# A change to a kernel

A Trainium2 kernel in raw Bass. Each change is traced through the code before it is run; then its result is given, and at the end why.

## The kernel

This version passes the check below.

~~~python
from contextlib import ExitStack
import concourse.bass as bass
import numpy as np
from concourse import mybir
F32 = mybir.dt.float32
F32R = mybir.dt.float32r
I32 = mybir.dt.int32
ALU = mybir.AluOpType
ACT = mybir.ActivationFunctionType
AX_X = mybir.AxisListType.X
P = 128
F = 512
FC = F // P
N = 512
T = N // P
M = 20
L = 11
H = 16
DH = F // H
D = 2
H4 = P // DH
HG = H // H4
GD = HG * D
BLK = H4 * M
S = GD * BLK
SH = S // 2
SC = S // P
G2 = HG // 2
GE = FC * G2
LG = 3
WR = 3
NEG = -9000000000000000.0
SCALE = 1.0 / np.sqrt(DH)
def build(nc, B, a, out):
    KV = B * M
    RC = 2 * B
    RQ = RC + 2
    VB_ROWS = (P // M) * M
    v_chunks = [(r, min(VB_ROWS, KV - r)) for r in range(0, KV, VB_ROWS)]
    with ExitStack() as ctx:
        def sb(name, shape, dt=F32, stack=ctx):
            return stack.enter_context(nc.sbuf_tensor(name, shape, dt))
        def sem(name):
            return ctx.enter_context(nc.semaphore(name))
        gen = ctx.enter_context(nc.psum_tensor("gen", [P, 2, 512], F32))
        aff = ctx.enter_context(nc.psum_tensor("aff", [P, 2, 2, 512], F32))
        tp = ctx.enter_context(nc.psum_tensor("tp", [P, 2, 512], F32))
        w1h, w1l = sb("w1h", [P, FC, F], F32R), sb("w1l", [P, FC, F], F32R)
        wq = sb("wq", [P, HG, D, F])
        ident = sb("ident", [P, P])
        pmask = sb("pmask", [P, HG, 2, H4])
        wb = sb("wb", [P, L + 1])
        onehot = sb("onehot", [RQ, B])
        thr = sb("thr", [RQ, 2])
        ones34 = sb("ones34", [P, RQ])
        qb = sb("qb", [RQ, F], F32R)
        qsel = sb("qsel", [RQ, N], F32R)
        bosum = sb("bosum", [P, HG])
        x = [sb(f"x{s}", [P, FC, N]) for s in range(2)]
        bd = sb("bd", [P, GD, 2, H4, M])
        msk = sb("msk", [P, T, D, M, L], I32)
        prod = sb("prod", [P, T, D * M, L])
        vb = sb("vb", [P, T, D, M])
        cond = sb("cond", [P, T, D, M])
        neg = sb("neg", [P, T, D, M])
        bx = sb("bx", [P, T, D, M])
        cb = sb("cb", [P, S])
        khc = sb("khc", [P, 2, GD, M])
        vc = sb("vc", [P, SC, 2, DH])
        mx = sb("mx", [P, T, GD * H4])
        ssum = sb("ssum", [P, T, GD * H4])
        rcp = sb("rcp", [P, T, GD * H4])
        xs = sb("xs", [P, 2, N])
        xh, xl = sb("xh", [P, FC, N], F32R), sb("xl", [P, FC, N], F32R)
        def slots(*held):
            made = {}
            for k in range(max(len(h) for h in held)):
                with ExitStack() as own:
                    for n, h in enumerate(held):
                        name, shape, dt = h[min(k, len(h) - 1)]
                        made.setdefault(name, sb(name if k < len(h) else f"{name}_held{k}", shape, dt, own))
            return made
        weights, feats = [P, FC, D, F], [P, FC, KV]
        pro = slots(
            [("wself", [P, 2, FC, F], F32)],
            [("kvx", feats, F32), ("kvl", feats, F32R)],
            [("qhi", [RQ, F], F32R)],
            [("bqd", [P, GD, GD * H4], F32)],
            [("wkT", weights, F32), ("wkl", weights, F32R)],
            [("wkh", weights, F32R)],
            [("sfkvh", feats, F32R)],
            [("kvq", [RQ, B, M], F32R)],
            [("c4", [GD * H4, B, M], F32)],
            [("q4", [P, FC, RQ], F32)],
            [("woT", weights, F32), ("wol", weights, F32R)],
            [("rows", [1, FC * D * F], F32), ("woh", weights, F32R)],
            [("sfkvl", feats, F32R)],
            [("kvh", feats, F32R)],
            [("bkc", [P, GD], F32)],
            [("bo", [P, D, HG], F32)])
        wkT, wkh, wkl, woT, woh, wol = (pro[n] for n in ("wkT", "wkh", "wkl", "woT", "woh", "wol"))
        kvx, kvh, kvl, kvq, sfkvh, sfkvl = (pro[n] for n in ("kvx", "kvh", "kvl", "kvq", "sfkvh", "sfkvl"))
        qhi, bqd, c4, q4, rows, bkc, bo = (pro[n] for n in ("qhi", "bqd", "c4", "q4", "rows", "bkc", "bo"))
        w1raw, w2T = pro["wself"][:, 0], pro["wself"][:, 1]
        kh = pro["wself"][:].rearrange("p w c f -> p (w c f)")[:, 0:B * GD * M].rearrange("p (b g m) -> p b g m", b=B, g=GD)
        vsb = x[1][:].rearrange("p c n -> p (c n)").rearrange("p (g h t e) -> p g h t e", g=GD, h=H4, t=2)
        sfh, sfl = sb("sfh", [P, FC, N], F32R), sb("sfl", [P, FC, N], F32R)
        sff = [sb("sff0", [P, FC, N])]
        gh, gl = sb("gh", [P, FC, 2, S], F32R), sb("gl", [P, FC, 2, S], F32R)
        z = sb("z", [P, T, S])
        sff.append(sb("sff1", [P, FC, N]))
        wth, wtl = sb("wth", [P, WR, N], F32R), sb("wtl", [P, WR, N], F32R)
        vbh, vbl = sb("vbh", [P, HG, 2, H4, DH], F32R), sb("vbl", [P, HG, 2, H4, DH], F32R)
        kh_dram = nc.dram_tensor("kh_scratch", (P, B * GD * M), F32, kind="Internal").ap()
        c_dram = nc.dram_tensor("c_scratch", (B, S), F32, kind="Internal").ap()
        v_dram = nc.dram_tensor("v_scratch", (B, S, 2 * DH), F32, kind="Internal").ap()
        s_small, s_q4, s_w1, s_w2, s_kvx = sem("small_in"), sem("q4_in"), sem("w1_in"), sem("w2_in"), sem("kvx_in")
        s_wk, s_wo, s_wq = sem("wk_in"), sem("wo_in"), sem("wq_in")
        s_zero, s_w1h, s_w1l, s_kvh, s_kvl = sem("zeroed"), sem("w1_high"), sem("w1_low"), sem("kvx_high"), sem("kvx_low")
        s_wkh, s_wkl, s_woh, s_wol = sem("wk_high"), sem("wk_low"), sem("wo_high"), sem("wo_low")
        s_q, s_qhi, s_qb, s_kvs, s_kvq = sem("q_ready"), sem("q_high"), sem("qb_done"), sem("kv_sums"), sem("kv_sel")
        s_sfk, s_sfkh, s_sfkl = sem("kv_feat"), sem("kv_feat_high"), sem("kv_feat_low")
        s_kp, s_k, s_cp, s_c4 = sem("k_ready"), sem("k_done"), sem("bqk_ready"), sem("bqk_done")
        s_vp, s_vhi, s_vlo, s_bo = sem("v_ready"), sem("v_high_done"), sem("v_low_done"), sem("bout_sum")
        s_cst, s_vst = sem("bqk_stored"), sem("v_stored")
        s_xin = [[sem(f"x{s}_in{c}") for c in range(FC)] for s in range(2)]
        s_out = [sem("out_stored0"), sem("out_stored1")]
        s_mskin, s_khin, s_cin, s_vin = sem("mask_in"), sem("kh_in"), sem("bqk_in"), sem("v_in")
        s_xh, s_xl, s_xl2, s_xs = (sem("x_high_done"), sem("x_low_done"), sem("x_low_done2"),
                                   sem("x_sums"))
        s_rs, s_nz = sem("rowsum_ready"), sem("qsel_done")
        s_sf, s_sff, s_sfl = sem("sf_ready"), sem("sf_full_done"), sem("sf_low_done")
        s_bd = sem("k_blocks_done")
        s_g, s_gh, s_gl = sem("g_ready"), sem("g_high_done"), sem("g_low_done")
        s_aff, s_z, s_mx = sem("scores_ready"), sem("z_done"), sem("max_done")
        s_sub, s_exp, s_sum, s_rcp, s_w = (sem("shifted"), sem("exp_done"), sem("sum_done"),
                                           sem("recip_done"), sem("weights_done"))
        s_tp, s_wth, s_wtl = sem("transposed"), sem("wt_high_done"), sem("wt_low_done")
        s_vb, s_pv, s_u, s_relu, s_y = (sem("v_blocks_done"), sem("attn_ready"), sem("sum_sf_done"),
                                        sem("relu_done"), sem("out_done"))
        s_prod, s_vred, s_cond, s_neg, s_mk, s_bx = (sem("label_prod"), sem("label_sum"), sem("cond_done"),
                                                     sem("neg_done"), sem("label_bias_done"), sem("bias_done"))
        block = ctx.enter_context(nc.Block())
        SMALL = 8
        RS, SF, PV = (1 + 2 * FC, 0), (2 + 2 * FC, 1), (1 + FC, 2 + 3 * FC)
        def bank(use):
            return use % 2
        def g_part(g, f, k):
            return g[:, f].rearrange("p b (g e) -> p g b e", g=HG)[:, 2 * k:2 * k + 2]
        def g_bank(k):
            return aff[:, k, :, 0:SH].rearrange("p g (b e) -> p g b e", b=2)
        def batches(eng, body):
            if B > 2:
                with eng.Fori(0, B // 2 - 1) as i:
                    for par in range(2):
                        body(i * 2 + par, par, i, 2)
            body(B - 2, 0, B // 2 - 1, 1)
            body(B - 1, 1, B // 2 - 1, 0)
        @block.sync
        def _(sp):
            def load_x(b, slot, c):
                sp.dma_start(x[slot][:, c, :], a["x"][bass.ds(b, 1), :, c].rearrange("o p n -> p (o n)")).then_inc(s_xin[slot][c], 16)
            def load_mask(b):
                sp.dma_start(msk[:].rearrange("p t d m l -> p t (d m l)"),
                             a["mask"][bass.ds(b, 1)].rearrange("o t p e -> p (o t) e")).then_inc(s_mskin, 16)
            def load_k(pair):
                sp.dma_start(khc[:].rearrange("p b g m -> p (b g m)"),
                             kh_dram[:, bass.ds(pair * (2 * GD * M), 2 * GD * M)]).then_inc(s_khin, 16)
            def load_c(b):
                sp.dma_start(cb[:], c_dram[bass.ds(b, 1)].to_broadcast([P, S])).then_inc(s_cin, 16)
            def load_v(b):
                sp.dma_start(vc[:].rearrange("p c t g -> p c (t g)"),
                             v_dram[bass.ds(b, 1)].rearrange("o (c p) e -> p (o c) e", p=P)).then_inc(s_vin, 16)
            sp.dma_start(w2T, a["w2T"]).then_inc(s_w2, 16)
            sp.dma_start(q4[:], a["q4"]).then_inc(s_q4, 16)
            sp.dma_start(rows[:, 0:RQ + F], a["rows"]).then_inc(s_q4, 16)
            sp.dma_start(w1raw, a["w1T"]).then_inc(s_w1, 16)
            sp.dma_start(kvx[:], a["kvx"]).then_inc(s_kvx, 16)
            for dst, src in ((thr, "thr"), (ones34, "ones34"), (onehot, "onehot"), (bkc, "bkc"), (bqd, "bqd"), (wb, "wb"),
                             (pmask, "pmask"), (bo, "bo")):
                sp.dma_start(dst[:], a[src]).then_inc(s_small, 16)
            sp.dma_start(wkT[:], a["wkT"]).then_inc(s_wk, 16)
            for c in range(FC):
                load_x(0, 0, c)
            sp.dma_start(woT[:], a["woT"]).then_inc(s_wo, 16)
            sp.dma_start(wq[:], a["wq"]).then_inc(s_wq, 16)
            sp.dma_start(ident[:], a["ident"]).then_inc(s_wq, 16)
            load_mask(0)
            sp.wait_ge(s_k, GD)
            half = B * GD * M // 2
            for s in range(2):
                sp.dma_start(kh_dram[:, s * half:(s + 1) * half],
                             kh.rearrange("p b g m -> p (b g m)")[:, s * half:(s + 1) * half]).then_inc(s_out[s], 16)
            for s in range(2):
                sp.wait_ge(s_out[s], 16)
            load_k(0)
            sp.wait_ge(s_c4, 1)
            sp.dma_start(c_dram.rearrange("b (g m) -> g b m", g=GD * H4), c4[:]).then_inc(s_cst, 16)
            sp.wait_ge(s_cst, 16)
            load_c(0)
            v_rows = v_dram.rearrange("b (i m) e -> b m i e", m=M)
            for c, (r, nr) in enumerate(v_chunks):
                sp.wait_ge(s_vlo, D * (c + 1))
                for i in range(nr // M):
                    sp.dma_start(v_rows[r // M + i], vsb[i * M:(i + 1) * M].rearrange("p g h t e -> p (g h) (t e)")).then_inc(s_vst, 16)
            sp.wait_ge(s_mk, 1)
            load_mask(1)
            sp.wait_ge(s_vst, 16 * B)
            for c in range(FC):
                load_x(1, 1, c)
            load_v(0)
            def batch(b, slot, i, ahead):
                if ahead == 2 and slot == 0:
                    sp.wait_ge(s_bd, i + 1)
                    load_k(i + 1)
                if ahead >= 1:
                    sp.wait_ge(s_bx, b * T + T)
                    load_c(b + 1)
                if ahead >= 2:
                    sp.wait_ge(s_mk, b + 2)
                    load_mask(b + 2)
                if ahead >= 1:
                    sp.wait_ge(s_vb, b + 1)
                    load_v(b + 1)
                for j in range(HG):
                    sp.wait_ge(s_y, b * HG + (j + 1))
                    sp.dma_start(out[bass.ds(b, 1), :, j].rearrange("o p n -> p (o n)"), sff[slot][:, j, :]).then_inc(s_out[slot], 16)
                    if ahead >= 2:
                        load_x(b + 2, slot, j)
                if ahead < 2:
                    sp.wait_ge(s_out[slot], i * (16 * HG) + 16 * HG + 16)
            batches(sp, batch)
        @block.tensor
        def _(pe):
            def query():
                pe.wait_ge(s_q4, 32)
                pe.wait_ge(s_w2, 16)
                for c in range(FC):
                    nc.tensor.matmul(gen[0:RQ, 0, :], q4[:, c, :], w2T[:, c, :], start=(c == 0), stop=False)
                nc.tensor.matmul(gen[0:RQ, 0, :], rows[:, 0:RQ], rows[:, RQ:RQ + F], start=False, stop=True).then_inc(s_q, 1)
            def key_self_feat():
                pe.wait_ge(s_small, 16 * SMALL)
                pe.wait_ge(s_kvx, 16)
                for c in range(FC):
                    mm = nc.tensor.matmul(gen[0:RQ, 1, 0:KV], ones34[:], kvx[:, c, :], start=(c == 0), stop=(c == FC - 1))
                mm.then_inc(s_kvs, 1)
                pe.wait_ge(s_kvl, 1)
                for f in range(FC):
                    cols = slice(f * P, (f + 1) * P)
                    for c in range(FC):
                        if f == 0:
                            pe.wait_ge(s_w1l, c + 1)
                        parts(aff[:, f // 2, f % 2, 0:KV], (w1h[:, c, cols], w1l[:, c, cols]), (kvh[:, c, :], kvl[:, c, :]), c == 0, False)
                pe.wait_ge(s_qb, 1)
                pe.wait_ge(s_kvq, 1)
                for f in range(FC):
                    nc.tensor.matmul(aff[:, f // 2, f % 2, 0:KV], qb[:, f * P:(f + 1) * P], kvq[:].rearrange("r b m -> r (b m)"),
                                     start=False, stop=True).then_inc(s_sfk, 1)
            def keys():
                pe.wait_ge(s_sfkl, FC)
                for g in range(GD):
                    if g >= 2:
                        pe.wait_ge(s_k, g - 1)
                    cols = slice((g // D) * P, (g // D + 1) * P)
                    for c in range(FC):
                        if g == 0:
                            pe.wait_ge(s_wkl, c + 1)
                        mm = parts(gen[:, g % 2, 0:KV], (wkh[:, c, g % D, cols], wkl[:, c, g % D, cols]),
                                   (sfkvh[:, c, :], sfkvl[:, c, :]), c == 0, c == FC - 1)
                    mm.then_inc(s_kp, 1)
                pe.wait_ge(s_k, GD)
                for g in range(GD):
                    mm = nc.tensor.matmul(aff[0:GD * H4, 0, 0, 0:KV].rearrange("h (b m) -> h b m", m=M), bqd[:, g, :], kh[:, :, g, :],
                                          start=(g == 0), stop=(g == GD - 1))
                mm.then_inc(s_cp, 1)
            def values(c):
                r, nr = v_chunks[c]
                for d in range(D):
                    n = c * D + d
                    if n >= 2:
                        pe.wait_ge(s_vlo, n - 1)
                    for f in range(FC):
                        if n == 0:
                            pe.wait_ge(s_wol, f + 1)
                        mm = parts(tp[0:nr, d, :], (sfkvh[:, f, r:r + nr], sfkvl[:, f, r:r + nr]), (woh[:, f, d, :], wol[:, f, d, :]),
                                   f == 0, f == FC - 1)
                    mm.then_inc(s_vp, 1)
            def parts(acc, lhs, rhs, first, last):
                (lh, ll), (rh, rl) = lhs, rhs
                nc.tensor.matmul(acc, lh, rh, start=first, stop=False)
                nc.tensor.matmul(acc, lh, rl, start=False, stop=False)
                return nc.tensor.matmul(acc, ll, rh, start=False, stop=last)
            def row_sums(n, odd):
                pe.wait_ge(s_xs, n * 2 + 2)
                nc.tensor.matmul(gen[0:RQ, bank(RS[odd]), :], ones34[:], xs[:, 0, :], start=True, stop=True).then_inc(s_rs, 1)
            def self_feat(n, odd, f):
                if f >= 2:
                    pe.wait_ge(s_sfl, n * FC + (f - 1))
                if f == 1:
                    pe.wait_ge(s_nz, n + 1)
                acc = gen[:, bank(SF[odd] + f), :]
                cols = slice(f * P, (f + 1) * P)
                for c in range(FC):
                    if f == 0:
                        if c < FC // 2:
                            pe.wait_ge(s_xl, n * (FC // 2) + (c + 1))
                        else:
                            pe.wait_ge(s_xl2, n * (FC // 2) + (c - FC // 2 + 1))
                    parts(acc, (w1h[:, c, cols], w1l[:, c, cols]), (xh[:, c, :], xl[:, c, :]), c == 0, False)
                if f == 0:
                    pe.wait_ge(s_nz, n + 1)
                nc.tensor.matmul(acc, qb[:, cols], qsel[:], start=False, stop=True).then_inc(s_sf, 1)
            def key_products(pair, f, first=False):
                if f == 0:
                    pe.wait_ge(s_bd, pair + 1)
                    if not first:
                        pe.wait_ge(s_z, pair * (2 * T))
                for hg in range(HG):
                    if f > 0 and hg % 2 == 0:
                        pe.wait_ge(s_gl, pair * GE + (f - 1) * G2 + (hg // 2 + 1))
                    for d in range(D):
                        mm = nc.tensor.matmul(aff[:, hg // 2, hg % 2, 0:SH].rearrange("p (b d e) -> p b d e", b=2, d=D)[:, :, d],
                                              wq[:, hg, d, f * P:(f + 1) * P], bd[:, hg * D + d].rearrange("p b h m -> p b (h m)"),
                                              start=True, stop=True)
                    if hg % 2 == 1:
                        mm.then_inc(s_g, 1)
            def scores(b, slot, pair, tiles):
                pe.wait_ge(s_sfl, b * FC + FC)
                pe.wait_ge(s_gl, pair * GE + GE)
                for t in tiles:
                    if t >= 2:
                        pe.wait_ge(s_z, b * T + (t - 1))
                    for f in range(FC):
                        sh, sl = sfh[:, f, t * P:(t + 1) * P], sfl[:, f, t * P:(t + 1) * P]
                        for i, (s, g) in enumerate(((sh, gh), (sh, gl), (sl, gh))):
                            for half in range(2):
                                mm = nc.tensor.matmul(aff[:, t % 2, half, 0:SH], s, g[:, f, slot, half * SH:(half + 1) * SH],
                                                      start=(f == 0 and i == 0), stop=(f == FC - 1 and i == 2))
                    mm.then_inc(s_aff, 1)
            def transposes(b, slot, c):
                if c == 0:
                    pe.wait_ge(s_w, b * T + T)
                if c >= 2:
                    pe.wait_ge(s_wtl, b * SC + (c - 1))
                for t in range(T):
                    mm = nc.tensor.transpose(tp[:, (slot * SC + c) % 2, t * P:(t + 1) * P], z[:, t, c * P:(c + 1) * P], ident[:])
                mm.then_inc(s_tp, 1)
            def attend(b, slot, j, ahead):
                if j == 0:
                    pe.wait_ge(s_vb, b + 1)
                if j < 2 and ahead >= 1:
                    pe.wait_ge(s_sfl, (b + 1) * FC + (FC - 1 + j))
                if j >= 2:
                    pe.wait_ge(s_u, b * HG + (j - 1))
                pe.wait_ge(s_wtl, b * SC + (j + 2))
                for k in range(2):
                    mm = parts(gen[:, bank(PV[slot] + j), :],
                               (vbh[:, j, k].rearrange("p h g -> p (h g)"), vbl[:, j, k].rearrange("p h g -> p (h g)")),
                               (wth[:, (j + k) % WR, :], wtl[:, (j + k) % WR, :]), k == 0, k == 1)
                mm.then_inc(s_pv, 1)
            query()
            key_self_feat()
            keys()
            values(0)
            pe.wait_ge(s_wq, 32)
            row_sums(0, 0)
            self_feat(0, 0, 0)
            self_feat(0, 0, 1)
            values(1)
            self_feat(0, 0, 2)
            key_products(0, 0, True)
            key_products(0, 1, True)
            for c in range(2, len(v_chunks)):
                values(c)
            self_feat(0, 0, 3)
            key_products(0, 2, True)
            key_products(0, 3, True)
            def batch(b, slot, i, ahead):
                n, odd = b + 1, 1 - slot
                next_g = ahead >= 1 and slot == 1
                scores(b, slot, i, range(T - 1))
                if ahead >= 1:
                    row_sums(n, odd)
                scores(b, slot, i, range(T - 1, T))
                if ahead >= 1:
                    for f in range(FC - 1):
                        self_feat(n, odd, f)
                if next_g:
                    key_products(i + 1, 0)
                transposes(b, slot, 0)
                transposes(b, slot, 1)
                if ahead >= 1:
                    self_feat(n, odd, FC - 1)
                if next_g:
                    key_products(i + 1, 1)
                transposes(b, slot, 2)
                transposes(b, slot, 3)
                for j in range(HG):
                    attend(b, slot, j, ahead)
                    if next_g and j < 2:
                        key_products(i + 1, j + 2)
                    if j + 4 < SC:
                        transposes(b, slot, j + 4)
            batches(pe, batch)
        @block.scalar
        def _(act):
            def x_high(n, slot, i, c):
                act.wait_ge(s_xin[slot][c], i * 16 + 16)
                nc.scalar.activation(xh[:, c, :], x[slot][:, c, :], ACT.Copy).then_inc(s_xh, 1)
            def labels(n, some):
                for l in some:
                    last = nc.scalar.activation(prod[:, :, :, l], msk[:, :, :, :, l].rearrange("p t d m -> p t (d m)"), ACT.Copy, scale=wb[:, l:l + 1])
                last.then_inc(s_prod, 1)
            def evict_sf(n, slot, f):
                act.wait_ge(s_sf, n * FC + (f + 1))
                src = gen[:, bank(SF[slot] + f), :]
                nc.scalar.activation(sfh[:, f, :], src, ACT.Copy)
                nc.scalar.activation(sff[slot][:, f, :], src, ACT.Identity, bias=bosum[:, f:f + 1]).then_inc(s_sff, 1)
            def k_blocks(pair):
                act.wait_ge(s_khin, pair * 16 + 16)
                for h in range(H4):
                    r = slice(h * DH, (h + 1) * DH)
                    last = nc.scalar.activation(bd[r, :, :, h, :], khc[r].rearrange("p b g m -> p g b m"), ACT.Copy)
                last.then_inc(s_bd, 1)
            def evict_g(pair, f):
                for k in range(G2):
                    act.wait_ge(s_g, pair * GE + f * G2 + (k + 1))
                    nc.scalar.activation(g_part(gh, f, k), g_bank(k), ACT.Copy).then_inc(s_gh, 1)
            def evict_wt(b, slot, c):
                act.wait_ge(s_tp, b * SC + (c + 1))
                if c >= WR:
                    act.wait_ge(s_pv, b * HG + (c - WR + 1))
                nc.scalar.activation(wth[:, c % WR, :], tp[:, (slot * SC + c) % 2, :], ACT.Copy).then_inc(s_wth, 1)
            def relu(b, slot, j):
                act.wait_ge(s_u, b * HG + (j + 1))
                nc.scalar.activation(sff[slot][:, j, :], sff[slot][:, j, :], ACT.Relu).then_inc(s_relu, 1)
            def value_high(c):
                r, nr = v_chunks[c]
                for d in range(D):
                    act.wait_ge(s_vp, c * D + d + 1)
                    if c > 0 and d == 0:
                        act.wait_ge(s_vst, 16 * (r // M))
                    vv = vsb[0:nr].rearrange("p (g d) h t e -> p d g h t e", d=D)
                    for g in range(HG):
                        hi = nc.scalar.activation(vv[:, d, g, :, 0, :].bitcast(F32R),
                                                  tp[0:nr, d, g * P:(g + 1) * P].rearrange("p (h e) -> p h e", h=H4), ACT.Copy)
                    hi.then_inc(s_vhi, 1)
            act.wait_ge(s_w1, 16)
            for c in range(FC):
                nc.scalar.activation(w1h[:, c], w1raw[:, c], ACT.Copy).then_inc(s_w1h, 1)
            act.wait_ge(s_kvx, 16)
            nc.scalar.activation(kvh[:], kvx[:], ACT.Copy).then_inc(s_kvh, 1)
            act.wait_ge(s_wk, 16)
            for c in range(FC):
                nc.scalar.activation(wkh[:, c], wkT[:, c], ACT.Copy).then_inc(s_wkh, 1)
            for f in range(FC):
                act.wait_ge(s_sfk, f + 1)
                nc.scalar.activation(sfkvh[:, f, :], aff[:, f // 2, f % 2, 0:KV], ACT.Copy).then_inc(s_sfkh, 1)
            for c in range(FC):
                x_high(0, 0, 0, c)
            act.wait_ge(s_wo, 16)
            for c in range(FC):
                nc.scalar.activation(woh[:, c], woT[:, c], ACT.Copy).then_inc(s_woh, 1)
            act.wait_ge(s_cp, 1)
            nc.scalar.activation(c4[:].rearrange("h b m -> h (b m)"), aff[0:GD * H4, 0, 0, 0:KV], ACT.Copy).then_inc(s_c4, 1)
            value_high(0)
            act.wait_ge(s_zero, 1)
            k_blocks(0)
            act.wait_ge(s_mskin, 16)
            for g in range(LG):
                labels(0, range(g, L, LG))
            act.wait_ge(s_bo, 1)
            for s in range(2):
                act.wait_ge(s_out[s], 16)
            evict_sf(0, 0, 0)
            evict_sf(0, 0, 1)
            value_high(1)
            evict_sf(0, 0, 2)
            evict_g(0, 0)
            evict_g(0, 1)
            for c in range(2, len(v_chunks)):
                value_high(c)
            evict_sf(0, 0, 3)
            evict_g(0, 2)
            evict_g(0, 3)
            def batch(b, slot, i, ahead):
                n, other = b + 1, 1 - slot
                if ahead >= 1:
                    act.wait_ge(s_sf, b * FC + FC)
                    for c in range(FC):
                        x_high(n, other, i + slot, c)
                for t in range(T):
                    if ahead >= 1 and t == T - 1:
                        act.wait_ge(s_out[other], (i + slot) * (16 * HG) + 16)
                        evict_sf(n, other, 0)
                    act.wait_ge(s_sub, b * T + (t + 1))
                    nc.scalar.activation(z[:, t, :], z[:, t, :], ACT.Exp).then_inc(s_exp, 1)
                    if ahead >= 1 and t < LG:
                        if t == 0:
                            act.wait_ge(s_mskin, n * 16 + 16)
                            act.wait_ge(s_vred, b * D + D)
                        labels(n, range(t, L, LG))
                if ahead >= 1:
                    evict_sf(n, other, 1)
                    if slot == 1:
                        k_blocks(i + 1)
                    evict_sf(n, other, 2)
                next_g = ahead >= 1 and slot == 1
                if next_g:
                    evict_g(i + 1, 0)
                evict_wt(b, slot, 0)
                evict_wt(b, slot, 1)
                if ahead >= 1:
                    evict_sf(n, other, FC - 1)
                if next_g:
                    evict_g(i + 1, 1)
                evict_wt(b, slot, 2)
                for j in range(HG):
                    if j + WR < SC:
                        evict_wt(b, slot, j + WR)
                    if next_g and j < 2:
                        evict_g(i + 1, j + 2)
                    relu(b, slot, j)
            batches(act, batch)
        @block.vector
        def _(dve):
            def select(n, slot):
                dve.wait_ge(s_rs, n + 1)
                nc.vector.tensor_scalar(qsel[:], gen[0:RQ, bank(RS[slot]), :], thr[:, 0:1], onehot[:, bass.ds(n, 1)],
                                        ALU.not_equal, ALU.mult).then_inc(s_nz, 1)
            def x_low(n, slot):
                for c in range(FC // 2, FC):
                    dve.wait_ge(s_xh, n * FC + (c + 1))
                    nc.vector.tensor_tensor(xl[:, c, :], x[slot][:, c, :], xh[:, c, :].bitcast(F32), ALU.subtract).then_inc(s_xl2, 1)
            def x_sums(n, slot):
                dve.wait_ge(s_xh, n * FC + FC)
                nc.vector.tensor_tensor(xs[:], x[slot][:, 0:2], x[slot][:, 2:4], ALU.add).then_inc(s_xs, 1)
                dve.wait_ge(s_xs, n * 2 + 1)
                nc.vector.tensor_tensor(xs[:, 0], xs[:, 0], xs[:, 1], ALU.add).then_inc(s_xs, 1)
            def sf_low(n, slot, f):
                dve.wait_ge(s_sff, n * FC + (f + 1))
                nc.vector.tensor_tensor(sfl[:, f, :], gen[:, bank(SF[slot] + f), :], sfh[:, f, :].bitcast(F32),
                                        ALU.subtract).then_inc(s_sfl, 1)
            def g_low(pair, f):
                for k in range(G2):
                    dve.wait_ge(s_gh, pair * GE + f * G2 + (k + 1))
                    nc.vector.tensor_tensor(g_part(gl, f, k), g_bank(k), g_part(gh, f, k).bitcast(F32), ALU.subtract).then_inc(s_gl, 1)
            def wt_low(b, slot, c):
                dve.wait_ge(s_wth, b * SC + (c + 1))
                nc.vector.tensor_tensor(wtl[:, c % WR, :], tp[:, (slot * SC + c) % 2, :], wth[:, c % WR, :].bitcast(F32),
                                        ALU.subtract).then_inc(s_wtl, 1)
            def add_sf(b, slot, j):
                dve.wait_ge(s_pv, b * HG + (j + 1))
                nc.vector.tensor_tensor(sff[slot][:, j, :], gen[:, bank(PV[slot] + j), :], sff[slot][:, j, :],
                                        ALU.add).then_inc(s_u, 1)
            def label_sum(n, d):
                if d == 0:
                    dve.wait_ge(s_prod, n * LG + LG)
                nc.vector.tensor_reduce(vb[:, :, d, :], prod[:, :, d * M:(d + 1) * M], AX_X, ALU.add).then_inc(s_vred, 1)
            def label_mask(n):
                dve.wait_ge(s_mskin, n * 16 + 16)
                nc.vector.tensor_reduce(cond[:], msk[:], AX_X, ALU.add).then_inc(s_cond, 1)
                dve.wait_ge(s_cond, n + 1)
                nc.vector.tensor_scalar(neg[:], cond[:], 0.0, NEG, ALU.is_le, ALU.mult).then_inc(s_neg, 1)
            def label_bias(n):
                dve.wait_ge(s_vred, n * D + D)
                dve.wait_ge(s_neg, n + 1)
                nc.vector.scalar_tensor_tensor(bx[:], vb[:], wb[:, L:L + 1], neg[:], ALU.add, ALU.add).then_inc(s_mk, 1)
            def shift(b, t):
                dve.wait_ge(s_aff, b * T + (t + 1))
                dve.wait_ge(s_bx, b * T + (t + 1))
                zt = z[:, t, :].rearrange("p (s e) -> p s e", s=2)
                nc.vector.tensor_tensor(zt, aff[:, t % 2, :, 0:SH], zt, ALU.add).then_inc(s_z, 1)
                dve.wait_ge(s_z, b * T + (t + 1))
                nc.vector.tensor_reduce(mx[:, t, :], z[:, t, :].rearrange("p (g m) -> p g m", m=M), AX_X, ALU.max).then_inc(s_mx, 1)
            def total(b, t):
                dve.wait_ge(s_exp, b * T + (t + 1))
                nc.vector.tensor_reduce(ssum[:, t, :], z[:, t, :].rearrange("p (g m) -> p g m", m=M), AX_X, ALU.add).then_inc(s_sum, 1)
                dve.wait_ge(s_sum, b * T + (t + 1))
                nc.vector.reciprocal(rcp[:, t, :], ssum[:, t, :]).then_inc(s_rcp, 1)
            def value_low(c):
                r, nr = v_chunks[c]
                for d in range(D):
                    dve.wait_ge(s_vhi, c * D + d + 1)
                    vv = vsb[0:nr].rearrange("p (g d) h t e -> p d g h t e", d=D)
                    for g in range(HG):
                        lo = nc.vector.tensor_tensor(vv[:, d, g, :, 1, :], tp[0:nr, d, g * P:(g + 1) * P].rearrange("p (h e) -> p h e", h=H4),
                                                     vv[:, d, g, :, 0, :], ALU.subtract)
                    lo.then_inc(s_vlo, 1)
            def key(g):
                dve.wait_ge(s_kp, g + 1)
                nc.vector.tensor_scalar(kh[:, :, g, :], gen[:, g % 2, 0:KV].rearrange("p (b m) -> p b m", m=M), bkc[:, g:g + 1], float(SCALE),
                                        ALU.add, ALU.mult).then_inc(s_k, 1)
            nc.vector.memset(bd[:], 0.0).then_inc(s_zero, 1)
            for c in range(FC):
                dve.wait_ge(s_w1h, c + 1)
                nc.vector.tensor_tensor(w1l[:, c], w1raw[:, c], w1h[:, c].bitcast(F32), ALU.subtract).then_inc(s_w1l, 1)
            dve.wait_ge(s_kvh, 1)
            dve.wait_ge(s_kvs, 1)
            nc.vector.tensor_tensor(kvl[:], kvx[:], kvh[:].bitcast(F32), ALU.subtract).then_inc(s_kvl, 1)
            dve.wait_ge(s_small, 16 * SMALL)
            dve.wait_ge(s_q, 1)
            nc.vector.tensor_copy(qhi[:], gen[0:RQ, 0, :]).then_inc(s_qhi, 1)
            nc.vector.scalar_tensor_tensor(kvq[:], gen[0:RQ, 1, 0:KV].rearrange("r (b m) -> r b m", m=M), thr[:, 0:1],
                                           onehot[:].unsqueeze(2).to_broadcast([RQ, B, M]), ALU.not_equal, ALU.mult).then_inc(s_kvq, 1)
            dve.wait_ge(s_qhi, 1)
            nc.vector.scalar_tensor_tensor(qb[:], qhi[:].bitcast(F32), thr[:, 1:2], gen[0:RQ, 0, :], ALU.mult, ALU.add).then_inc(s_qb, 1)
            nc.vector.tensor_tensor(bosum[:], bo[:, 0], bo[:, 1], ALU.add).then_inc(s_bo, 1)
            for c in range(FC):
                dve.wait_ge(s_wkh, c + 1)
                nc.vector.tensor_tensor(wkl[:, c], wkT[:, c], wkh[:, c].bitcast(F32), ALU.subtract).then_inc(s_wkl, 1)
            for f in range(FC):
                dve.wait_ge(s_sfkh, f + 1)
                nc.vector.tensor_tensor(sfkvl[:, f, :], aff[:, f // 2, f % 2, 0:KV], sfkvh[:, f, :].bitcast(F32), ALU.subtract).then_inc(s_sfkl, 1)
            for g in range(GD):
                key(g)
                if g >= GD - FC:
                    c = g - (GD - FC)
                    dve.wait_ge(s_woh, c + 1)
                    nc.vector.tensor_tensor(wol[:, c], woT[:, c], woh[:, c].bitcast(F32), ALU.subtract).then_inc(s_wol, 1)
            x_sums(0, 0)
            x_low(0, 0)
            value_low(0)
            select(0, 0)
            sf_low(0, 0, 0)
            sf_low(0, 0, 1)
            value_low(1)
            label_mask(0)
            sf_low(0, 0, 2)
            g_low(0, 0)
            label_sum(0, 0)
            g_low(0, 1)
            label_sum(0, 1)
            label_bias(0)
            for c in range(2, len(v_chunks)):
                value_low(c)
            sf_low(0, 0, 3)
            g_low(0, 2)
            g_low(0, 3)
            def batch(b, slot, i, ahead):
                n, other = b + 1, 1 - slot
                shift(b, 0)
                shift(b, 1)
                if ahead >= 1:
                    x_sums(n, other)
                total(b, 0)
                shift(b, 2)
                if ahead >= 1:
                    x_low(n, other)
                    select(n, other)
                total(b, 1)
                shift(b, 3)
                total(b, 2)
                if ahead >= 1:
                    sf_low(n, other, 0)
                total(b, 3)
                if ahead >= 1:
                    label_mask(n)
                    sf_low(n, other, 1)
                    for d in range(D):
                        label_sum(n, d)
                    label_bias(n)
                    sf_low(n, other, 2)
                next_g = ahead >= 1 and slot == 1
                if next_g:
                    g_low(i + 1, 0)
                wt_low(b, slot, 0)
                wt_low(b, slot, 1)
                if ahead >= 1:
                    sf_low(n, other, FC - 1)
                if next_g:
                    g_low(i + 1, 1)
                wt_low(b, slot, 2)
                for j in range(HG):
                    add_sf(b, slot, j)
                    if j + WR < SC:
                        wt_low(b, slot, j + WR)
                    if next_g and j < 2:
                        g_low(i + 1, j + 2)
            batches(dve, batch)
        @block.gpsimd
        def _(pool):
            def x_low(n, slot, c):
                pool.wait_ge(s_xh, n * FC + (c + 1))
                nc.gpsimd.tensor_tensor(xl[:, c, :], x[slot][:, c, :], xh[:, c, :].bitcast(F32), ALU.subtract).then_inc(s_xl, 1)
            def v_blocks(n):
                pool.wait_ge(s_vin, n * 16 + 16)
                for part, dst in enumerate((vbh, vbl)):
                    for k in range(2):
                        last = nc.gpsimd.tensor_tensor(
                            dst[:, :, k], vc[:, k:k + HG, part, :].unsqueeze(2).to_broadcast([P, HG, H4, DH]),
                            pmask[:, :, k, :].unsqueeze(3).to_broadcast([P, HG, H4, DH]), ALU.mult)
                last.then_inc(s_vb, 1)
            def bias(n, t):
                for d in range(D):
                    last = nc.gpsimd.tensor_tensor(
                        z[:, t, :].rearrange("p (g d h m) -> p g d h m", g=HG, d=D, h=H4)[:, :, d],
                        cb[:].rearrange("p (g d h m) -> p g d h m", g=HG, d=D, h=H4)[:, :, d],
                        bx[:, t, d, :].unsqueeze(1).unsqueeze(1).to_broadcast([P, HG, H4, M]), ALU.add)
                last.then_inc(s_bx, 1)
            def heads(v, t):
                return v[:, t, :].unsqueeze(2).to_broadcast([P, GD * H4, M])
            def zt(t):
                return z[:, t, :].rearrange("p (g m) -> p g m", m=M)
            def sub_max(b, t):
                pool.wait_ge(s_mx, b * T + (t + 1))
                nc.gpsimd.tensor_tensor(zt(t), zt(t), heads(mx, t), ALU.subtract).then_inc(s_sub, 1)
            def normalise(b, t):
                pool.wait_ge(s_rcp, b * T + (t + 1))
                nc.gpsimd.tensor_tensor(zt(t), zt(t), heads(rcp, t), ALU.mult).then_inc(s_w, 1)
            pool.wait_ge(s_small, 16 * SMALL)
            for c in range(FC // 2):
                x_low(0, 0, c)
            pool.wait_ge(s_mk, 1)
            pool.wait_ge(s_cin, 16)
            pool.wait_ge(s_vp, D * len(v_chunks))
            bias(0, 0)
            bias(0, 1)
            def batch(b, slot, i, ahead):
                n = b + 1
                if ahead >= 1:
                    x_low(n, 1 - slot, 0)
                sub_max(b, 0)
                bias(b, 2)
                if ahead >= 1:
                    x_low(n, 1 - slot, 1)
                sub_max(b, 1)
                bias(b, 3)
                normalise(b, 0)
                sub_max(b, 2)
                normalise(b, 1)
                sub_max(b, 3)
                normalise(b, 2)
                normalise(b, 3)
                v_blocks(b)
                for j in range(HG):
                    pool.wait_ge(s_relu, b * HG + (j + 1))
                    nc.gpsimd.tensor_tensor(sff[slot][:, j, :], sff[slot][:, j, :], x[slot][:, j, :], ALU.add).then_inc(s_y, 1)
                    if ahead >= 1 and j % 2 == 1:
                        if j == 1:
                            pool.wait_ge(s_mk, n + 1)
                            pool.wait_ge(s_cin, n * 16 + 16)
                            pool.wait_ge(s_tp, b * SC + SC)
                        bias(n, j // 2)
            batches(pool, batch)
def kernel(x, cond_1024, mask_BxSxSx11_ik0, L0_cond_W_self, L0_cond_b_self, L0_cond_w_bias, L0_cond_b_bias,
           L0_cond_Wq, L0_cond_bq, L0_cond_Wk, L0_cond_bk, L0_cond_Wout, L0_cond_bout):
    import concourse.bacc as bacc
    from concourse.bass_utils import run_bass_kernel_spmd
    f32 = np.float32
    B = x.shape[0]
    x, q, adj = np.asarray(x), np.asarray(cond_1024), np.asarray(mask_BxSxSx11_ik0)
    Ws, Wq, Wk, Wo = (np.asarray(v) for v in (L0_cond_W_self, L0_cond_Wq, L0_cond_Wk, L0_cond_Wout))
    bq, bk, bo, bs = (np.asarray(v) for v in (L0_cond_bq, L0_cond_bk, L0_cond_bout, L0_cond_b_self))
    wbias, bbias = np.asarray(L0_cond_w_bias), np.asarray(L0_cond_b_bias)
    RQ = 2 * B + 2
    def chunked(wT):
        return np.ascontiguousarray(wT.reshape(FC, P, *wT.shape[1:]).swapaxes(0, 1))
    ins = {}
    ins["x"] = np.ascontiguousarray(x.reshape(B, N, FC, P).transpose(0, 3, 2, 1))
    edges = np.stack([adj[:, :, :M, :], adj[:, :M].transpose(0, 2, 1, 3)], axis=2)
    ins["mask"] = np.ascontiguousarray(edges.reshape(B, T, P, D * M * L))
    ins["w1T"] = chunked(Ws[:, :F].T)
    ins["w2T"] = chunked(Ws[:, F:].T)
    ins["wq"] = np.ascontiguousarray(Wq.reshape(D, HG, P, F).transpose(2, 1, 0, 3))
    ins["wkT"] = chunked(Wk.transpose(2, 0, 1))
    ins["woT"] = chunked(Wo.reshape(D, F, F).transpose(2, 0, 1))
    q4 = np.zeros((F, RQ), f32)
    q4[:, :B] = q.T
    q4[:, B:2 * B] = q.T
    ins["q4"] = chunked(q4)
    ind = np.zeros(RQ, f32)
    ind[2 * B:] = 1
    ins["rows"] = np.concatenate([ind, bs])[None]
    ins["bo"] = np.ascontiguousarray(bo.reshape(D, HG, P).transpose(2, 0, 1))
    ins["kvx"] = np.ascontiguousarray(x[:, :M].reshape(B * M, FC, P).transpose(2, 1, 0))
    ins["bkc"] = np.ascontiguousarray(bk.reshape(D, HG, P).transpose(2, 1, 0).reshape(P, GD))
    bqd = np.zeros((H4, DH, HG, D, HG, D, H4), f32)
    for hg, d, h in np.ndindex(HG, D, H4):
        bqd[h, :, hg, d, hg, d, h] = bq.reshape(D, HG, H4, DH)[d, hg, h]
    ins["bqd"] = bqd.reshape(P, GD, GD * H4)
    ins["wb"] = np.ascontiguousarray(np.broadcast_to(np.concatenate([wbias, bbias.reshape(1)]), (P, L + 1)))
    ins["ident"] = np.eye(P, dtype=f32)
    r = np.arange(RQ)
    onehot = ((r[:, None] % B == np.arange(B)) | (r[:, None] >= 2 * B)).astype(f32)
    ins["onehot"] = onehot
    ins["thr"] = np.stack([(r >= 2 * B), -((r >= B) & (r != 2 * B)).astype(f32)], axis=1).astype(f32)
    ins["ones34"] = np.ascontiguousarray(np.broadcast_to((r < 2 * B).astype(f32), (P, RQ)))
    p, j, k, h = np.ogrid[:P, :HG, :2, :H4]
    row = (j + k) * P + p
    ins["pmask"] = ((row // (D * BLK) == j) & (row // M % H4 == h)).astype(f32)
    nc = bacc.Bacc("TRN2", target_bir_lowering=False, num_devices=1)
    aps = {}
    for name, v in ins.items():
        aps[name] = nc.dram_tensor(f"in_{name}", v.shape, mybir.dt.from_np(v.dtype), kind="ExternalInput").ap()
    out = nc.dram_tensor("out_y", (B, P, FC, N), F32, kind="ExternalOutput").ap()
    build(nc, B, aps, out)
    res = run_bass_kernel_spmd(nc, [{f"in_{n}": v for n, v in ins.items()}], core_ids=[0])
    y = res.results[0]["out_y"]
    return np.ascontiguousarray(y.transpose(0, 3, 2, 1).reshape(B, N, F))
~~~

## The check

Each version is built for the chip and then run in the instruction-level simulator with its race detector on. The run must end, and the outputs must be finite and agree with the reference within bounds. A version can fail by a data race, a semaphore race, a deadlock, NaN or inf, wrong values, a read of memory that it has not written, or a refusal by the build. The simulator fills memory that was never written with NaN and refuses most reads of bytes that still belong to an earlier tile.

## Change 1, to the kernel above

~~~diff
--- before.py
+++ after.py
@@ -28,7 +28,8 @@
 G2 = HG // 2
 GE = FC * G2
 LG = 3
-WR = 3
+WR = 4
+WB = 3
 NEG = -9000000000000000.0
 SCALE = 1.0 / np.sqrt(DH)
 def build(nc, B, a, out):
@@ -324,13 +325,15 @@
                                               start=True, stop=True)
                     if hg % 2 == 1:
                         mm.then_inc(s_g, 1)
-            def scores(b, slot, pair, tiles):
+            def scores(b, slot, pair, ahead):
                 pe.wait_ge(s_sfl, b * FC + FC)
                 pe.wait_ge(s_gl, pair * GE + GE)
-                for t in tiles:
+                for t in range(T):
                     if t >= 2:
                         pe.wait_ge(s_z, b * T + (t - 1))
                     for f in range(FC):
+                        if ahead >= 1 and t == T - 1 and f == FC // 2:
+                            row_sums(b + 1, 1 - slot)
                         sh, sl = sfh[:, f, t * P:(t + 1) * P], sfl[:, f, t * P:(t + 1) * P]
                         for i, (s, g) in enumerate(((sh, gh), (sh, gl), (sl, gh))):
                             for half in range(2):
@@ -378,10 +381,7 @@
             def batch(b, slot, i, ahead):
                 n, odd = b + 1, 1 - slot
                 next_g = ahead >= 1 and slot == 1
-                scores(b, slot, i, range(T - 1))
-                if ahead >= 1:
-                    row_sums(n, odd)
-                scores(b, slot, i, range(T - 1, T))
+                scores(b, slot, i, ahead)
                 if ahead >= 1:
                     for f in range(FC - 1):
                         self_feat(n, odd, f)
@@ -516,8 +516,8 @@
                     evict_g(i + 1, 1)
                 evict_wt(b, slot, 2)
                 for j in range(HG):
-                    if j + WR < SC:
-                        evict_wt(b, slot, j + WR)
+                    if j + WB < SC:
+                        evict_wt(b, slot, j + WB)
                     if next_g and j < 2:
                         evict_g(i + 1, j + 2)
                     relu(b, slot, j)
@@ -657,9 +657,7 @@
                 if ahead >= 1:
                     label_mask(n)
                     sf_low(n, other, 1)
-                    for d in range(D):
-                        label_sum(n, d)
-                    label_bias(n)
+                    label_sum(n, 0)
                     sf_low(n, other, 2)
                 next_g = ahead >= 1 and slot == 1
                 if next_g:
@@ -667,14 +665,16 @@
                 wt_low(b, slot, 0)
                 wt_low(b, slot, 1)
                 if ahead >= 1:
+                    label_sum(n, 1)
+                    label_bias(n)
                     sf_low(n, other, FC - 1)
                 if next_g:
                     g_low(i + 1, 1)
                 wt_low(b, slot, 2)
                 for j in range(HG):
                     add_sf(b, slot, j)
-                    if j + WR < SC:
-                        wt_low(b, slot, j + WR)
+                    if j + WB < SC:
+                        wt_low(b, slot, j + WB)
                     if next_g and j < 2:
                         g_low(i + 1, j + 2)
             batches(dve, batch)
~~~

### Trace

1. The diff, hunk by hunk.
- Constants: `WR` goes from 3 to 4 and `WB = 3` is new. This touches the shapes `[P, WR, N]` of `wth`/`wtl`, the index `c % WR`, and the `s_pv` wait in `evict_wt`.
- PE `scores`: one call covers all tiles, and `row_sums(b + 1, 1 - slot)` moves inside at t=3, f=2. This touches `aff[:, 1]`, `gen` bank `RS`, `s_xs`, `s_rs`.
- PE `batch`: the split calls become one.
- ACT loop: look-ahead `j + WB`; `s_tp`, `s_pv`, `s_wth`.
- DVE `batch`: `label_sum(n, 1)` and `label_bias(n)` move behind `wt_low(b, slot, 1)`; `vb`, `prod`, `bx`, `s_vred`, `s_mk`.
- DVE loop: look-ahead `j + WB`; `s_wtl`.

2. Numbers. T=4, FC=4, DH=32, H4=4, HG=4, GD=8, BLK=80, S=640, SH=320, SC=5. Chunk c of the ring now sits in slot c%4: 0,1,2,3,0. With `WB = 3` the loops still issue c=3 at j=0 and c=4 at j=1, so the counts stay at 5 per batch on `s_wth` and `s_wtl`.

3. Space. `wth` and `wtl` each grow by 512×4 = 2048 bytes, 4096 in all. The prologue set is large, so the sum is formed, in bytes per partition.
- Fixed: w1h, w1l 16384; wq 16384; ident 512; pmask 128; wb 48; qb, qsel 4096; bosum 16; thr 8; x 16384; bd 5120; msk 7040; prod 7040; vb, cond, neg, bx 2560; cb 2560; khc 1280; vc 1280; mx, ssum, rcp 1536; xs 4096; xh, xl 16384. Total 102856.
- B is not printed. The name `ones34` suggests RQ=34, so B=16 and KV=320; onehot 64 and ones34 136 bring the total to 103056.
- In `slots` each round allocates and frees on its own stack, so the rounds overlay. One round holds wself 16384, kvx 5120, qhi 2048, bqd 1024, wkT 16384, wkh 16384, sfkvh 5120, kvq 1280, c4 1280, q4 544, woT 16384, rows 4096 in round 0 or woh 16384 in round 1, sfkvl 5120, kvh 5120, bkc 32, bo 32. Round 0 is 96352 and round 1 is 108640. The peak of 211696 is untouched by the diff.
- After `slots` the steady buffers reuse that area: sfh, sfl 16384; sff0 8192; gh, gl 40960; z 10240; sff1 8192; wth, wtl 16384; vbh, vbl 8192. Total 108544, previously 104448. This is 96 bytes below round 1, so the peak does not rise.

4. Aliasing. Do the moved buffers now overlay prologue data that is still live? Offsets within the area, alignment padding ignored.
- Round 1: woT/wol starts at 65568 and ends at 81952; woh 81952–98336; sfkvl 98336–103456; kvh 103456–108576; bkc and bo 108576–108640.
- Steady: z 65536–75776; sff1 75776–83968; wth 83968–92160; wtl 92160–100352; vbh 100352–104448; vbl 104448–108544.
- New overlaps: `wtl` over `sfkvl`, and `vbh`/`vbl` over `sfkvl` and `kvh`. `vbl` stops 32 bytes short of `bkc`.
- The last reader of woh and sfkvl is PE in `values`, signalled by `s_vp`; kvh is last read by PE in `key_self_feat`, before that. Pool waits `pool.wait_ge(s_vp, D * len(v_chunks))` before any batch, which covers `v_blocks`.
- The first write of `wth` waits `s_tp`, raised by transposes that follow `s_w` from Pool. `wtl` waits `s_wth`. Both lie behind that same `s_vp` wait.
- Should padding push `vbl` onto `bkc` or `bo`: their readers are `key` and the `bosum` add on DVE, with `s_k` waited by PE before `values` and `s_bo` waited by ACT before `value_high(1)`. The suspicion is closed.

5. Ring reuse within a batch. `if c >= WR: act.wait_ge(s_pv, b * HG + (c - WR + 1))` now fires only at c=4 and waits b*4+1. Slot 0 is read by attend j=0 (slots 0,1) only until it is rewritten, so the wait fits. Slot 3 is read by j=2 (2,3) and j=3 (3,0), both guarded by `s_wtl >= b*5 + j + 2`, which gives 4 and 5. `wt_low(4)` follows `s_wth` and thereby `s_pv`.

6. Ring reuse across batches. `evict_wt(b, ·, 3)` has lost its `s_pv` wait. Can it overwrite slot 3 while attend(b-1, 3) reads it? ACT ran `relu(b-1, ·, 3)` earlier, which waited `s_u >= (b-1)*4+4`. That count comes from `add_sf`, which waited `s_pv` at the same value. All attends of b-1 are therefore complete before ACT enters batch b. For b=0 slot 3 has no earlier reader. The `tp` banks stay guarded by `s_wtl >= b*5 + c - 1`.

7. `row_sums` inside an open accumulation group. It has `start=True` and writes `gen` bank `RS[odd]` (1 or 0), while the open groups are in `aff[:, 1, 0]` and `aff[:, 1, 1]`. The Trainium skill, PSUM — Partial Sum Buffer, says a first matmul clears the written-bits only of the bank that holds its output, so the score sums survive. Is that gen bank free? The call now comes after the wait `s_z >= b*4+2` at t=3, so later than before. DVE's `shift(b, 0)` follows `add_sf(b-1, 3)` on its queue, and `s_sfl >= b*4+4` covers the self-feature readers. No wait was lost.

8. Deadlock at `s_xs`. PE waits n*2+2 mid-tile. DVE issues `x_sums` after `shift(b,1)`, which needs only `s_aff` for tiles 0 and 1, and `s_xh` from ACT's opening `x_high` calls. `select` needs `s_rs`, raised before the rest of tile 3. `shift(b,3)` follows `select`, and PE finishes tile 3 with no further wait. No cycle forms.

9. The delayed label work.
- `prod`: the next `labels` waits `s_vred >= b*D + D`, a count that includes the moved `label_sum(n,1)`, issued in the previous batch.
- `bx`: `label_bias(n)` overwrites what `bias(b, 3)` read. `shift(b,3)` waited `s_bx >= b*4+4` earlier on DVE. Readers wait `s_mk >= n + 1`.
- `vb`: `label_bias` waits `s_vred >= n*2+2` and `s_neg`.
- `s_mk` now follows `wt_low(b,1)`, which depends on `s_tp` and `s_w`. SP waits `s_mk >= b + 2`, then loads mask b+2, waits `s_vb`, and loads v for b+1. Pool's `v_blocks(b)` needs the v load issued in SP's batch b-1. The transposes depend on nothing from SP's batch b. In odd slots `key_products` needs `s_bd`, whose `load_k` went out in the preceding even batch.
- `msk` overwrite: `s_mk` implies both `s_prod` (through `label_sum(n,0)`) and `s_cond` have been met.
- The last batch (ahead=0) skips all of this, and the totals of `s_mk` and `s_vred` match the old ones.

10. Weighing. No fault was found. The riskiest new access is `evict_wt(b, ·, 3)` without an `s_pv` wait, closed by `act.wait_ge(s_u, b * HG + (j + 1))` in the previous batch's `relu`. The shifted overlay is closed by Pool's `s_vp` wait. The residual risk is space: the 96-byte margin rests on B=16 and on unprinted padding. The version is expected to pass.

Verdict before the run: it passes the check (chance of passing: 85 in 100).

### Result

The version passed the check.

## Why change 1 passed

A near version deadlocked:

~~~text
DeadlockException: Deadlock detected!
simulate(): machine quiescent with 25 timeline(s) still parked — deadlock:
  core 0 I-1853: parked on SemWait { wait: SyncWait { sync_type: semaphore, id: 175, ant_name: Some("sum_sf_done"), wait_mode: sem_ge_reg, wait_value: None, wait_reg: Some("Activation_tmp_1787") }, receive_overhead_ns: 8 }
  core 0 I-2349: parked on SemWait { wait: SyncWait { sync_type: semaphore, id: 171, ant_name: Some("wt_high_done"), wait_mode: sem_ge_reg, wait_value: None, wait_reg: Some("DVE_tmp_2346") }, receive_overhead_ns: 7 }
[cut]
~~~

From that version to this one:

~~~diff
--- before.py
+++ after.py
@@ -30,4 +30,5 @@
 LG = 3
 WR = 4
+WB = 3
 NEG = -9000000000000000.0
 SCALE = 1.0 / np.sqrt(DH)
@@ -516,6 +517,6 @@
                 evict_wt(b, slot, 2)
                 for j in range(HG):
-                    if j + WR < SC:
-                        evict_wt(b, slot, j + WR)
+                    if j + WB < SC:
+                        evict_wt(b, slot, j + WB)
                     if next_g and j < 2:
                         evict_g(i + 1, j + 2)
@@ -673,6 +674,6 @@
                 for j in range(HG):
                     add_sf(b, slot, j)
-                    if j + WR < SC:
-                        wt_low(b, slot, j + WR)
+                    if j + WB < SC:
+                        wt_low(b, slot, j + WB)
                     if next_g and j < 2:
                         g_low(i + 1, j + 2)
~~~

The ring depth and the look-ahead shared one constant. The rule comes from the code: each batch must raise `s_wth` and `s_wtl` SC = 5 times, because the waits count from `b * SC`. Chunks 0, 1, 2 go before the loop. `if j + WB < SC:` with `WB = 3` issues chunks 3 and 4 at j = 0, 1.

The near version tests `j + WR < SC` with `WR = 4`. Only chunk 4 is issued, at j = 0, and chunk 3 is skipped. In batch 0 ACT runs `evict_wt` for chunks 0, 1, 2, 4, so `s_wth` stops at 4. DVE's `wt_low` for chunk 4 waits `b * SC + (c + 1)` = 5, which is likely I-2349, parked on `wt_high_done`. DVE never reaches `add_sf` for j = 1, so `s_u` stays at 1. ACT's `relu` for j = 1 waits for 2, likely I-1853, parked on `sum_sf_done`. The fifth `s_wth` increment lies behind that `relu` on ACT's queue, which closes the cycle.

The old kernel had the same `j + WR` lines, and `WR = 3` protected them. Chunk 3 has lost its `s_pv` wait. `act.wait_ge(s_u, b * HG + (j + 1))` in the previous batch's last `relu` covers it. On a chip: not run.

The trace in hindsight. The forecast was right. Step 2 decided it (counts stay at 5), with step 6 closing chunk 3.

Step 3 is false at "rows 4096 in round 0" and "Round 0 is 96352". `rows` is 4096 fp32 elements, 16384 bytes, so round 0 is 108640; the peak 211696 stands.

Step 4 is false at "New overlaps: ... `vbh`/`vbl` over `sfkvl` and `kvh`". `vbl` starts at 104448, past the end of `sfkvl` at 103456. `vbh` over `sfkvl` and `vbl` over `kvh` existed before; only `wtl` over `sfkvl` and `vbh` over `kvh` are new.

Step 8 is false at "needs only `s_aff` for tiles 0 and 1". `shift` also waits `s_bx` at `b * T + (t + 1)`. Pool raises those two counts in its previous batch, or in the prologue for b = 0, so the finding of no cycle stands.

Steps 3 and 4 rested on the guessed B = 16 and on unprinted allocator layout and padding. The pass settles that the space fits.

To carry over. When a ring's depth constant is raised, check whether it also sets a loop's look-ahead. List the chunks issued before and inside the loop, and confirm that the increments per batch still equal the stride that the waits use (here `SC`).
